# DoRA token embedding, ternary-weight attention and top-two mixture of experts

A Trainium2 kernel in raw Bass, and a series of changes to it. Each change is traced through the code, then its result is given.

The kernel runs three phases in turn, `embed`, `attend` and `experts`, each a block in which every engine has its own queue and counting semaphores order the queues. `embed` gathers token rows into `H` on the `gpsimd` queue, streams the table in 32 chunks through four `W` buffers to form the column norms, and rounds the four attention weights into `wT`. `attend` pipelines 32 sequences, with steps for norm, fit, projection, scores, output and routing on different sequences at once, and stores its rows to `x2_dram`. `experts` computes a slot for each token and choice, then runs 71 blocks of 256 rows (16 shared, 39 routed, 16 shared) with alternating buffers, each fp32 operand split into a high and a low part for the matmuls. Counts such as `x_turned`, `xT_lo_done` and `h_done` rise by a fixed number per block, so each wait on them is an expression in the block number.

## The inputs

The reference program's inputs, by name, type and shape:

~~~text
x: int32 [32, 128]
L0_tok_weight: float32 [32000, 512]
L0_tok_lora_A: float32 [16, 32000]
L0_tok_lora_B: float32 [512, 16]
L0_tok_magnitude: float32 [512]
L0_attn_w_q: float32 [512, 512]
L0_attn_w_k: float32 [512, 512]
L0_attn_w_v: float32 [512, 512]
L0_attn_w_o: float32 [512, 512]
L0_ffn_Wr: float32 [8, 512]
L0_ffn_Wg: float32 [8, 352, 512]
L0_ffn_Wu: float32 [8, 352, 512]
L0_ffn_Wd: float32 [8, 512, 352]
L0_ffn_Wsg: float32 [704, 512]
L0_ffn_Wsu: float32 [704, 512]
L0_ffn_Wsd: float32 [512, 704]
~~~

## The kernel

This version passes the check below. Parts that the changes do not touch are left out, as marked.

~~~python
from contextlib import ExitStack
import concourse.bass as bass
from concourse import mybir
F32 = mybir.dt.float32
F32R = mybir.dt.float32r
BF16 = mybir.dt.bfloat16
I32 = mybir.dt.int32
U32 = mybir.dt.uint32
ALU = mybir.AluOpType
ACT = mybir.ActivationFunctionType
X_AXIS = mybir.AxisListType.X
P = 128
SEQS, T = 32, 128
D = 512
KT = D // P
HEADS, DH = 16, 32
GROUPS = P // DH
PER_GROUP = HEADS // GROUPS
VOCAB, RANK = 32000, 16
LORA_SCALE = 2.0
EXPERTS, TOP = 8, 2
LN_EPS = 1e-5
QUANT_MIN = 1e-5
QMAX = 127.0
ROUNDER = 1.5 * 2.0**23
CHUNK = 1000
CHUNKS = VOCAB // CHUNK
HALF = CHUNK // 2
SEQ_GROUP = 4
assert CHUNKS == SEQS
def after(eng, semaphore, value):
    if not isinstance(value, int) or value > 0:
        eng.wait_ge(semaphore, value)
def row(tile, i):
    return tile[:, bass.ds(i, 1), :].rearrange("p a d -> p (a d)")
def embed(nc, ids, table, table_t, lora_a, lora_a_t, lora_b_t, magnitude_t, attn_ws, H, wT, w_scale, S_bc, ident, ones):
    with ExitStack() as ctx:
        def sb(name, shape, dt=F32):
            return ctx.enter_context(nc.sbuf_tensor(name, shape, dt))
        def ps(name, shape):
            return ctx.enter_context(nc.psum_tensor(name, shape, F32))
        def sem(name):
            return ctx.enter_context(nc.semaphore(name))
        ids_i = sb("ids_i", [P, SEQS], I32)
        ids_f = sb("ids_f", [P, SEQS])
        wrap = sb("wrap", [P, SEQS])
        rows_i = sb("rows_i", [P, SEQS], I32)
        a_rows = sb("a_rows", [P, SEQS, DH])
        a_group = sb("a_group", [P, P])
        a_group_t = sb("a_group_t", [P, P])
        b_rep = sb("b_rep", [P, D])
        b_f = sb("b_f", [96, D])
        b_split = sb("b_split", [96, D], F32R)
        a_f = sb("a_f", [64, 4, CHUNK])
        a_split = [sb(f"a_split{i}", [96, CHUNK], F32R) for i in range(2)]
        W = sb("W", [P, 4, KT, CHUNK])
        part = sb("part", [P, 2, KT])
        total = sb("total", [P, KT])
        root = sb("root", [P, KT])
        half = sb("half", [P, KT])
        mag = sb("mag", [P, KT])
        col_scale = sb("col_scale", [P, KT])
        diag = sb("diag", [P, KT, P])
        w_sum = sb("w_sum", [P, 4])
        w_inv = sb("w_inv", [P, 4])
        norm_ps = [ps(f"norm_ps{i}", [P, 2, 512]) for i in range(2)]
        lora_ps = [ps(f"lora_ps{i}", [P, 512]) for i in range(2)]
        turn_ps = ps("turn_ps", [P, 512])
        misc_ps = ps("misc_ps", [P, 512])
        ids_in, ids_step = sem("ids_in"), sem("ids_step")
        rows_zeroed, operands_zeroed, const_ready, id_zero = sem("rows_zeroed"), sem("operands_zeroed"), sem("const_ready"), sem("id_zero")
        b_in = sem("b_in")
        gathered, rows_ready = sem("gathered"), sem("rows_ready")
        a_in = [sem(f"a_in{i}") for i in range(4)]
        w_in = [sem(f"w_in{i}") for i in range(4)]
        attn_in = sem("attn_in")
        b_hi, b_lo, a_hi, a_lo = sem("b_hi"), sem("b_lo"), sem("a_hi"), sem("a_lo")
        normed, added, squared, part_added, lora_free = sem("normed"), sem("added"), sem("squared"), sem("part_added"), sem("lora_free")
        grouped, group_turned, group_copied, lora_done = sem("grouped"), sem("group_turned"), sem("group_copied"), sem("lora_done")
        w_abs, w_tot, w_scaled, w_step = sem("w_abs"), sem("w_tot"), sem("w_scaled"), sem("w_step")
        rooted, scaled, diagonal, spread, norm_out = sem("rooted"), sem("scaled"), sem("diagonal"), sem("spread"), sem("norm_out")
        block = ctx.enter_context(nc.Block())
        trips = CHUNKS // 4
        w_f = [H[:, SEQS - (4 - n) * KT:SEQS - (3 - n) * KT, :] for n in range(4)]
        table_t_v = table_t.rearrange("(k p) v -> p k v", p=P)
        @block.sync
        def _(sp):
            sp.dma_start(ids_i[:, :], ids).then_inc(ids_in, 16)
            sp.wait_ge(operands_zeroed, 3)
            for r in range(3):
                sp.dma_start(b_f[32 * r:32 * r + RANK, :], lora_b_t).then_inc(b_in, 16)
            for j in range(GROUPS):
                sp.dma_start(b_rep[DH * j:DH * j + RANK, :], lora_b_t).then_inc(b_in, 16)
            sp.dma_start(mag[:, :], magnitude_t).then_inc(b_in, 16)
            sp.sem_inc(squared, 4 * KT)
            sp.sem_inc(a_lo, 4)
            with sp.Fori(0, trips) as g:
                for q in range(4):
                    c = g * 4 + q
                    sp.wait_ge(a_lo, c + 1)
                    for r in range(2):
                        sp.dma_start(a_f[32 * r:32 * r + RANK, q, :], lora_a[:, bass.ds(c * CHUNK, CHUNK)]).then_inc(a_in[q], 16)
                    sp.wait_ge(squared, (c + 1) * KT)
                    sp.dma_start(W[:, q, :, :], table_t_v[:, :, bass.ds(c * CHUNK, CHUNK)]).then_inc(w_in[q], 16)
        @block.gpsimd
        def _(pool):
            pool.memset(ident[:, :], 0.0).then_inc(id_zero, 1)
            pool.memset(ones[:, :], 1.0).then_inc(const_ready, 1)
            pool.memset(a_rows[:, :, :], 0.0).then_inc(rows_zeroed, 1)
            pool.memset(half[:, :], 0.5).then_inc(const_ready, 1)
            pool.wait_ge(id_zero, 1)
            pool.affine_select(out=ident[:, :], in_=ident[:, :], compare_op=ALU.not_equal, fill=1.0, base=0,
                               pattern=[[-1, P]], channel_multiplier=1).then_inc(const_ready, 1)
            pool.wait_ge(ids_step, 5)
            pool.wait_ge(rows_zeroed, 1)
            for i in range(SEQS):
                if i == SEQS - 4 * KT:
                    pool.wait_ge(w_step, 12)
                at = bass.IndirectOffsetOnAxis(ap=rows_i[:, i:i + 1], axis=0)
                pool.indirect_dma_start(out=H[:, i, :], out_offset=None, in_=table, in_offset=at).then_inc(gathered, 16)
                pool.indirect_dma_start(out=a_rows[:, i, 0:RANK], out_offset=None, in_=lora_a_t, in_offset=at).then_inc(gathered, 16)
                if i % SEQ_GROUP == SEQ_GROUP - 1:
                    pool.wait_ge(gathered, 32 * (i + 1))
                    pool.sem_inc(rows_ready, 1)
            pool.wait_ge(part_added, 2 + CHUNKS)
            pool.tensor_tensor(root[:, :], total[:, :], half[:, :], ALU.pow).then_inc(rooted, 1)
        @block.scalar
        def _(act):
            for n in range(4):
                act.dma_start(w_f[n], attn_ws[n].rearrange("(k p) c -> p k c", p=P)).then_inc(attn_in, 16)
            act.sem_inc(added, 2)
            act.wait_ge(attn_in, 16 * 4)
            for n in range(4):
                act.activation(wT[n][:, :, :], w_f[n], ACT.Abs, accum_out=w_sum[:, n:n + 1]).then_inc(w_abs, 1)
            act.wait_ge(b_in, 16 * 8)
            act.activation(b_split[:, :], b_f[:, :], ACT.Copy, scale=LORA_SCALE).then_inc(b_hi, 1)
            def high_part(c, g, q):
                act.wait_ge(a_in[q], (g + 1) * 32)
                act.wait_ge(normed, (c + 1) * KT)
                act.activation(a_split[q % 2][0:64, :], a_f[:, q, :], ACT.Copy).then_inc(a_hi, 1)
            def squares(c, q, first, last):
                for k in range(first, last):
# ... lines 143 to 164 left out
        def _(dve):
            dve.memset(b_f[:, :], 0.0).then_inc(operands_zeroed, 1)
            dve.memset(b_rep[:, :], 0.0).then_inc(operands_zeroed, 1)
            dve.memset(a_f[:, :, :], 0.0).then_inc(operands_zeroed, 1)
            dve.memset(total[:, :], 0.0).then_inc(const_ready, 1)
            dve.sem_inc(part_added, 2)
            dve.wait_ge(ids_in, 16)
            dve.tensor_copy(ids_f[:, :], ids_i[:, :]).then_inc(ids_step, 1)
            dve.wait_ge(ids_step, 1)
            dve.tensor_scalar(wrap[:, :], ids_f[:, :], 0.0, float(VOCAB), ALU.is_lt, ALU.mult).then_inc(ids_step, 1)
            dve.wait_ge(ids_step, 2)
            dve.tensor_tensor(ids_f[:, :], ids_f[:, :], wrap[:, :], ALU.add).then_inc(ids_step, 1)
            dve.wait_ge(ids_step, 3)
            dve.tensor_scalar(ids_f[:, :], ids_f[:, :], 0.0, float(VOCAB - 1), ALU.max, ALU.min).then_inc(ids_step, 1)
            dve.wait_ge(ids_step, 4)
            dve.tensor_copy(rows_i[:, :], ids_f[:, :]).then_inc(ids_step, 1)
            dve.wait_ge(b_hi, 1)
            dve.scalar_tensor_tensor(out=b_split[32:64, :], in0=b_f[32:64, :], scalar=LORA_SCALE, in1=b_split[32:64, :].bitcast(F32),
                                     op0=ALU.mult, op1=ALU.subtract).then_inc(b_lo, 1)
            def low_part(c, q):
                dve.wait_ge(a_hi, c + 1)
                dve.tensor_tensor(a_split[q % 2][64:96, :], a_f[0:32, q, :], a_split[q % 2][0:32, :].bitcast(F32),
                                  ALU.subtract).then_inc(a_lo, 1)
            def add_products(c, g, q, first, last):
                for k in range(first, last):
# ... lines 190 to 198 left out
            def group_rows(g):
                dve.wait_ge(rows_ready, g + 1)
                after(dve, group_turned, g)
                dve.tensor_scalar(a_group[:, :].rearrange("p (s r) -> p s r", s=SEQ_GROUP), a_rows[:, bass.ds(g * SEQ_GROUP, SEQ_GROUP), :],
# ... lines 203 to 206 left out
            def trip(g, last):
# ... lines 208 to 218 left out
                add_part(g * 4 + 3, 3)
            dve.wait_ge(const_ready, 4)
            low_part(0, 0)
            dve.wait_ge(w_tot, 1)
# ... lines 223 to 226 left out
            for n in range(4):
                dve.tensor_scalar(w_f[n], w_f[n], w_inv[:, n:n + 1], ROUNDER, ALU.mult, ALU.add).then_inc(w_step, 1)
            for n in range(4):
                dve.wait_ge(w_step, n + 1)
                dve.tensor_scalar(w_f[n], w_f[n], -ROUNDER, 1.0, ALU.add, ALU.min).then_inc(w_step, 1)
            for n in range(4):
                dve.wait_ge(w_step, 4 + n + 1)
                dve.tensor_scalar(wT[n][:, :, :], w_f[n], -1.0, None, ALU.max).then_inc(w_step, 1)
            group_rows(0)
            with dve.Fori(0, trips - 1) as g:
# ... lines 237 to 247 left out
        def _(pe):
            pe.sem_inc(normed, 2 * KT)
            pe.sem_inc(lora_free, 2)
            pe.wait_ge(const_ready, 4)
            pe.wait_ge(b_lo, 1)
            def products(c, q):
                pe.wait_ge(a_lo, 4 + c + 1)
                for k in range(KT):
                    pe.wait_ge(added, c * KT + k + 1)
# ... lines 257 to 291 left out
def attend(nc, router_t, x2_dram, H, wT, w_scale, S_bc, ident, ones, gate_values, gate_experts):
    with ExitStack() as ctx:
        def sb(name, shape, dt=F32):
            return ctx.enter_context(nc.sbuf_tensor(name, shape, dt))
        def pair(name, shape, dt=F32):
            return [sb(f"{name}{i}", shape, dt) for i in range(2)]
        def ps(name, shape, dt=F32):
            return ctx.enter_context(nc.psum_tensor(name, shape, dt))
        def sem(name):
            return ctx.enter_context(nc.semaphore(name))
# ... lines 302 to 323 left out
        QT = pair("QT", [P, KT, T])
        K_T = sb("K_T", [P, KT, T])
        KTx = pair("KTx", [P, KT, GROUPS, T])
        VX = pair("VX", [P, HEADS, DH + 1])
# ... lines 328 to 353 left out
        S = ps("S", [P, GROUPS, 512])
# ... lines 355 to 371 left out
        FIRST, LAST = -2, SEQS + 2
        LOOP_FROM, LOOP_TO = 6, SEQS - 2
        PROBS_BANK = (1, 0, 2, 1)
        def steps(eng, body):
            def run(k, odd):
                body(Live(k, odd, -2), Live(k, odd, -1), Live(k, odd, 0), Live(k, odd, 1), Live(k, odd, 2), Live(k, odd, 3))
# ... lines 378 to 385 left out
        def _(sp):
            sp.dma_start(wr[:, :, :], router_t.rearrange("(k p) e -> p k e", p=P)).then_inc(w_in, 16)
            def body(norm, fit, proj, score, out, route):
                if route.yes:
                    sp.wait_ge(x2_done, route.next)
                    sp.dma_start(x2_dram[bass.ds(route.i * T, T), :], x2[route.b][:, :]).then_inc(x2_out[route.b], 16)
            steps(sp, body)
            for b in range(2):
                sp.wait_ge(x2_out[b], 16 * SEQS // 2)
# ... lines 395 to 410 left out
            def body(norm, fit, proj, score, out, route):
                if norm.yes:
                    pool.tensor_tensor(row(H, norm.i), row(H, norm.i), S_bc[:, :], ALU.mult).then_inc(rows_scaled, 1)
                    pool.wait_ge(rows_scaled, norm.next)
                if fit.yes:
                    pool.wait_ge(dequant_done, fit.next)
                    after(pool, spread_done, fit.i - 1)
                    pool.tensor_tensor(diag[fit.b][:, :], ident[:, :], dequant[fit.b][:, 0:1].to_broadcast([P, P]), ALU.mult).then_inc(diag_done, 1)
                    pool.wait_ge(diag_done, fit.next)
                if proj.yes:
                    pool.wait_ge(K_scaled, proj.next)
                    after(pool, scores_done, (proj.i - 1) * GROUPS)
                    for n, j in enumerate((1, 3)):
                        at = slice(DH * j, DH * (j + 1))
                        pool.tensor_tensor(KTx[proj.b][at, :, j, :], K_T[at, :, :], ones[at, :].unsqueeze(1).to_broadcast([DH, KT, T]),
                                           ALU.mult).then_inc(KTx_odd, 1)
                        pool.wait_ge(KTx_odd, proj.i * 2 + n + 1)
                if norm.yes:
                    pool.wait_ge(moments_done, norm.next)
                    after(pool, y_done, norm.i)
                    pool.tensor_tensor(rstd[norm.b][:, 0:1], moments[norm.b][:, 1:2], eps[:, :], ALU.add).then_inc(eps_added, 1)
                    pool.wait_ge(eps_added, norm.next)
                    pool.tensor_tensor(rstd[norm.b][:, 1:2], rstd[norm.b][:, 0:1], minus_half[:, :], ALU.pow).then_inc(rstd_done, 1)
                    pool.wait_ge(rstd_done, norm.next)
                if out.yes:
                    pool.wait_ge(moments2_done, out.next)
                    pool.tensor_tensor(rstd2[:, 0:1], moments2[:, 1:2], eps[:, :], ALU.add).then_inc(eps2_added, 1)
                    pool.wait_ge(eps2_added, out.next)
                    after(pool, x2_done, out.i)
                    pool.tensor_tensor(rstd2[:, 1:2], rstd2[:, 0:1], minus_half[:, :], ALU.pow).then_inc(rstd2_done, 1)
                    pool.wait_ge(rstd2_done, out.next)
            steps(pool, body)
        @block.scalar
        def _(act):
            def body(norm, fit, proj, score, out, route):
                if fit.yes:
                    act.wait_ge(quant_done, fit.next)
                    after(act, xq_done, fit.i - 1)
                    act.activation(z[fit.b][:, :], y[fit.b][:, :], ACT.Copy, bias=ROUNDER, scale=quant[fit.b][:, 0:1]).then_inc(z_done, 1)
                if route.yes:
                    act.wait_ge(x2_turned, route.next)
                    after(act, logits_done, route.i)
                    act.activation(x2T[:, :, :], bank[1][:, :].rearrange("p (k t) -> p k t", k=KT), ACT.Copy).then_inc(x2T_done, 1)
                if proj.yes:
                    act.wait_ge(v_done, proj.next)
                    act.wait_ge(v_scaled, proj.next)
                    after(act, heads_done, (proj.i - 1) * GROUPS)
                    act.activation(VX[proj.b][:, :, 0:DH], bank[3][:, :].rearrange("p (h d) -> p h d", h=HEADS), ACT.Copy,
                                   scale=v_scale[proj.b][:, 0:1]).then_inc(V_done, 1)
                if out.yes:
                    act.wait_ge(quant2_done, out.next)
                    after(act, aq_done, out.i)
                    act.activation(z2[:, :], attn[:, :], ACT.Copy, bias=ROUNDER, scale=quant2[:, 0:1]).then_inc(z2_done, 1)
                if proj.yes:
                    act.wait_ge(K_scaled, proj.next)
                    after(act, scores_done, (proj.i - 1) * GROUPS)
                    for j in (0, 2):
                        at = slice(DH * j, DH * (j + 1))
                        act.activation(KTx[proj.b][at, :, j, :], K_T[at, :, :], ACT.Copy).then_inc(KTx_even, 1)
                if out.yes:
                    act.wait_ge(aq_turned, out.next)
                    after(act, projected, out.i)
                    act.activation(aqT[:, :, :], bank[0].bitcast(BF16)[:, 0:D].rearrange("p (k t) -> p k t", k=KT), ACT.Copy).then_inc(aqT_done, 1)
                if score.yes:
                    act.wait_ge(neg_turned, score.next)
                    after(act, shifted, score.i * GROUPS)
                    act.activation(negmax_t[:, :], bank[1][:, 0:P], ACT.Copy).then_inc(neg_t_done, 1)
                    for n in range(2):
                        act.wait_ge(shifted, score.i * GROUPS + 2 * n + 2)
                        after(act, prob_turned, score.i * GROUPS)
                        act.activation(prob[:, 2 * n:2 * n + 2, :], S[:, 2 * n:2 * n + 2, :], ACT.Exp).then_inc(exp_done, 1)
                if route.yes:
                    act.wait_ge(neg_logit_done, route.next)
                    after(act, gate_done, route.i)
                    act.activation(e_logit[:, :], bank[3][:, 0:EXPERTS], ACT.Exp, bias=neg_logit[:, 0:1], accum_out=e_sum[:, 0:1]).then_inc(e_done, 1)
                if score.yes:
                    for j in range(GROUPS):
                        act.wait_ge(prob_turned, score.i * GROUPS + j + 1)
                        after(act, heads_done, score.i * GROUPS)
                        act.activation(probT[:, j, :], bank[PROBS_BANK[j]][:, :], ACT.Copy).then_inc(probT_done, 1)
                if fit.yes:
                    act.wait_ge(xq_turned, fit.next)
                    after(act, v_done, fit.i - 1)
                    act.activation(xqT[fit.b][:, :, :], bank[0].bitcast(BF16)[:, 0:D].rearrange("p (k t) -> p k t", k=KT), ACT.Copy).then_inc(xqT_done, 1)
                    act.wait_ge(spread_done, fit.next)
                    after(act, K_scaled, fit.i)
                    act.activation(scale_bc[:, :], bank[3][:, 0:T], ACT.Copy).then_inc(scale_bc_done, 1)
            steps(act, body)
        @block.vector
        def _(dve):
# ... lines 501 to 509 left out
            def body(norm, fit, proj, score, out, route):
# ... lines 511 to 548 left out
                if out.yes:
                    dve.wait_ge(z2_done, out.next)
                    dve.tensor_scalar(aq[:, :], z2[:, :], -ROUNDER, None, ALU.add).then_inc(aq_done, 1)
                if score.yes:
                    row_maxima(2)
# ... lines 554 to 557 left out
                    dve.scalar_tensor_tensor(out=negmax[:, HEADS:2 * HEADS], in0=rowmax[:, :], scalar=-1.0, in1=negmax[:, 0:HEADS].bitcast(F32),
                                             op0=ALU.mult, op1=ALU.subtract).then_inc(neg_lo, 1)
                if norm.yes:
                    carry(rows_scaled, norm.next)
# ... lines 562 to 568 left out
                if fit.yes:
                    dve.wait_ge(z_done, fit.next)
                    after(dve, xq_turned, fit.i - 1)
                    dve.tensor_scalar(xq[fit.b][:, :], z[fit.b][:, :], -ROUNDER, None, ALU.add).then_inc(xq_done, 1)
                    dve.wait_ge(dequant_done, fit.next)
                    after(dve, V_done, fit.i - 1)
# ... lines 575 to 582 left out
                if norm.yes:
                    dve.wait_ge(rstd_done, norm.next)
                    after(dve, z_done, norm.i - 1)
                    dve.tensor_scalar(y[norm.b][:, :], row(H, norm.i), moments[norm.b][:, 0:1], rstd[norm.b][:, 1:2], ALU.subtract, ALU.mult).then_inc(y_done, 1)
                if out.yes:
                    carry(stats2_done, out.next)
# ... lines 589 to 597 left out
                if out.yes:
                    dve.wait_ge(rstd2_done, out.next)
                    after(dve, x2_out[out.b], (out.i // 2) * 16 if isinstance(out.i, int) else (out.i - out.b) * 8)
                    dve.tensor_scalar(x2[out.b][:, :], row(H, out.i), moments2[:, 0:1], rstd2[:, 1:2], ALU.subtract, ALU.mult).then_inc(x2_done, 1)
                if route.yes:
                    dve.wait_ge(e_done, route.next)
# ... lines 604 to 729 left out
ROUTED_F = 352
F_TILES = ((0, 128), (128, 128), (256, 96))
UP_COLS = KT * 2 * ROUTED_F
DOWN_COLS = len(F_TILES) * D
PACKED = UP_COLS + DOWN_COLS
PIECES = ((0, UP_COLS // 2), (UP_COLS // 2, UP_COLS), (UP_COLS, PACKED))
BLOCK = 2 * P
TOKENS = SEQS * T
SHARED_BLOCKS = TOKENS // BLOCK
ROUTED_BLOCKS = TOP * TOKENS // BLOCK + EXPERTS - 1
SLOT_TILES = ROUTED_BLOCKS * BLOCK // P
def experts(nc, packed, x2_dram, slot_token, y_dram, out, H, ident, ones, gate_values, gate_experts):
    with ExitStack() as ctx:
        def sb(name, shape, dt=F32):
            return ctx.enter_context(nc.sbuf_tensor(name, shape, dt))
        def ps(name, shape, dt=F32):
            return ctx.enter_context(nc.psum_tensor(name, shape, dt))
        def sem(name):
            return ctx.enter_context(nc.semaphore(name))
# ... lines 749 to 769 left out
        E, SE = EXPERTS, EXPERTS * SEQS
# ... lines 771 to 788 left out
        below = sb("below", [P, P])
        xT_ps = ps("xT_ps", [P, KT, BLOCK])
        up_ps = [ps(f"up_ps{j}", [P, 512]) for j in range(3)]
        down_ps = [ps(f"down_ps{j}", [P, 512]) for j in range(2)]
# ... lines 793 to 795 left out
        stage_in = [sem(f"stage_in{i}") for i in range(3)]
        w_hi_done = [sem(f"w_hi_done{i}") for i in range(3)]
        w_lo_done = [sem(f"w_lo_done{i}") for i in range(3)]
        rows_in = [sem(f"rows_in{i}") for i in range(2)]
        rows_gathered = [sem(f"rows_gathered{i}") for i in range(2)]
        x_turned, xT_hi_done, xT_lo_done = sem("x_turned"), sem("xT_hi_done"), sem("xT_lo_done")
        up_done, silu_done, h_done, h_hi_done, h_lo_done = sem("up_done"), sem("silu_done"), sem("h_done"), sem("h_hi_done"), sem("h_lo_done")
        down_done, y_taken, y_stored = sem("down_done"), sem("y_taken"), sem("y_stored")
        comb_in = [sem(f"comb_in{i}") for i in range(2)]
        combined, out_stored = sem("combined"), sem("out_stored")
        block = ctx.enter_context(nc.Block())
        B_FROM = SHARED_BLOCKS
        C_FROM = B_FROM + ROUTED_BLOCKS
        N = C_FROM + SHARED_BLOCKS
        LAST_W = ROUTED_BLOCKS + 1
        assert (C_FROM - B_FROM) % 2 == 1 and B_FROM % 2 == 0
        def w_of(n, kind):
            return 0 if kind == "A" else LAST_W if kind == "C" else n - (B_FROM - 1)
        def w_buffer(odd, kind):
            return (odd + 1) % 2 if kind == "B" else 0
        def each_block(eng, body):
            body(0, 0, "A", None, "A")
            body(1, 1, "A", "A", "A")
            with eng.Fori(0, (B_FROM - 4) // 2) as m:
                for u in range(2):
                    body(m * 2 + (2 + u), u, "A", "A", "A")
            body(B_FROM - 2, 0, "A", "A", "A")
            body(B_FROM - 1, 1, "A", "A", "B")
            body(B_FROM, 0, "B", "A", "B")
            body(B_FROM + 1, 1, "B", "B", "B")
            with eng.Fori(0, (ROUTED_BLOCKS - 5) // 2) as m:
                for u in range(2):
                    body(m * 2 + (B_FROM + 2 + u), u, "B", "B", "B")
            body(C_FROM - 3, 0, "B", "B", "B")
            body(C_FROM - 2, 1, "B", "B", "B")
            body(C_FROM - 1, 0, "B", "B", "C")
            body(C_FROM, 1, "C", "B", "C")
            with eng.Fori(0, (SHARED_BLOCKS - 2) // 2) as m:
                for u in range(2):
                    body(m * 2 + (C_FROM + 1 + u), u % 2, "C", "C", "C")
            body(N - 1, 0, "C", "C", None)
        @block.sync
        def _(sp):
            def load_weights(w, expert):
                for piece, (a, b) in enumerate(PIECES):
                    after(sp, w_lo_done[piece], w)
                    sp.dma_start(w_stage[:, a:b], packed[bass.ds(expert, 1), :, a:b].rearrange("e p c -> (e p) c")).then_inc(stage_in[piece], 16)
            def load_rows(n, odd, first):
                after(sp, x_turned, n - 1)
                for r in range(2):
                    sp.dma_start(xr[odd][:, r, :], x2_dram[bass.ds((n - first) * BLOCK + r * P, P), :]).then_inc(rows_in[odd], 16)
            def block_weights(r):
                load_weights(r + 1, sp.value_load(block_expert[0:1, bass.ds(r, 1)], min_val=0, max_val=EXPERTS - 1))
            def store_rows(r):
                sp.wait_ge(y_taken, (r + B_FROM + 1) * 2)
                sp.dma_start(y_dram[bass.ds(r * BLOCK, BLOCK), :].rearrange("(a p) d -> p a d", p=P), y[:, :, :]).then_inc(y_stored, 16)
            load_rows(0, 0, 0)
# ... lines 853 to 880 left out
            sp.wait_ge(out_stored, 16 * SEQS)
            sp.wait_ge(y_stored, 16 * ROUTED_BLOCKS)
        @block.gpsimd
        def _(pool):
            pool.iota(expert_no, pattern=[[1, E], [0, SEQS]], base=0, channel_multiplier=0, allow_small_or_imprecise_dtypes=True).then_inc(made, 1)
            pool.iota(block_no, pattern=[[1, ROUTED_BLOCKS], [0, E]], base=0, channel_multiplier=0, allow_small_or_imprecise_dtypes=True).then_inc(made, 1)
            pool.iota(token_i[:, :], pattern=[[T, SEQS]], base=0, channel_multiplier=1).then_inc(made, 1)
            pool.memset(nothing, 0).then_inc(made, 1)
            pool.memset(zeros, 0.0).then_inc(made, 1)
            pool.memset(below[:, :], 1.0).then_inc(masked, 1)
            pool.wait_ge(masked, 1)
            pool.affine_select(out=below[:, :], in_=below[:, :], compare_op=ALU.is_gt, fill=0.0, base=0, pattern=[[1, P]],
                               channel_multiplier=-1).then_inc(masked, 1)
            pool.wait_ge(table_zeroed, 16)
            pool.wait_ge(plan, 1)
            for t in range(TOP):
                for i in range(SEQS):
                    pool.indirect_dma_start(out=slot_token, out_offset=bass.IndirectOffsetOnAxis(ap=table_i[:, t * SEQS + i:t * SEQS + i + 1], axis=0),
                                            in_=token_i[:, i:i + 1], in_offset=None).then_inc(scattered, 16)
            pool.wait_ge(scattered, 16 * TOP * SEQS)
            pool.dma_start(slot_tokens[:, :], slot_token.rearrange("(p c) x -> p (c x)", p=P)).then_inc(table_in, 16)
            pool.wait_ge(table_in, 16)
            for r in range(ROUTED_BLOCKS):
                n = B_FROM + r
                pool.wait_ge(x_turned, n - 1)
                for a in range(2):
                    pool.indirect_dma_start(out=xr[n % 2][:, a, :], out_offset=None, in_=x2_dram,
                                            in_offset=bass.IndirectOffsetOnAxis(ap=slot_tokens[:, 2 * r + a:2 * r + a + 1], axis=0)).then_inc(rows_gathered[n % 2], 16)
            pool.wait_ge(y_stored, 16 * ROUTED_BLOCKS)
            for i in range(SEQS):
                after(pool, combined, (i - 1) * TOP)
                for t in range(TOP):
                    pool.indirect_dma_start(out=comb[i % 2][:, t, :], out_offset=None, in_=y_dram,
                                            in_offset=bass.IndirectOffsetOnAxis(ap=slot_i[:, t * SEQS + i:t * SEQS + i + 1], axis=0)).then_inc(comb_in[i % 2], 16)
        @block.scalar
        def _(act):
            def turned_hi(n, odd):
                act.wait_ge(x_turned, n + 1)
                after(act, up_done, (n - 1) * 3)
                act.activation(xT_hi[odd][:, :, :], xT_ps[:, :, :], ACT.Copy).then_inc(xT_hi_done, 1)
            def weights_hi(w, piece, buffer):
                a, b = PIECES[piece]
                act.wait_ge(stage_in[piece], (w + 1) * 16)
                act.activation(w_hi[buffer][:, a:b], w_stage[:, a:b], ACT.Copy).then_inc(w_hi_done[piece], 1)
            def take_y(n, kind):
                if kind == "B":
                    act.wait_ge(down_done, n * 2 + 2)
                    after(act, y_stored, (n - B_FROM) * 16)
                    act.activation(y[:, 1, :], down_ps[1][:, :], ACT.Copy).then_inc(y_taken, 1)
            def body(n, odd, kind, kind_before, kind_after):
                if kind_after:
                    turned_hi(n + 1, 1 - odd)
                new = kind_after == "B" or (kind, kind_after) == ("B", "C")
                w = w_of(n + 1, kind_after) if new else None
                buffer = w_buffer(1 - odd, kind_after) if new else None
                if new:
                    act.wait_ge(up_done, n * 3)
                    weights_hi(w, 0, buffer)
                    weights_hi(w, 1, buffer)
                for j, (_, f) in enumerate(F_TILES):
                    act.wait_ge(up_done, n * 3 + j + 1)
                    after(act, h_done, (n - 1) * 3 + j + 1)
                    act.activation(act_g[0:f, j, :], up_ps[j][0:f, 0:BLOCK], ACT.Silu).then_inc(silu_done, 1)
                    act.wait_ge(h_done, n * 3 + j + 1)
                    after(act, down_done, (n - 1) * 2)
                    act.activation(h_hi[odd][0:f, j, :], h[0:f, j, :], ACT.Copy).then_inc(h_hi_done, 1)
                take_y(n - 1, kind_before)
                if new:
                    act.wait_ge(down_done, n * 2)
                    weights_hi(w, 2, buffer)
            turned_hi(0, 0)
            for piece in range(3):
                weights_hi(0, piece, 0)
            each_block(act, body)
        @block.vector
        def _(dve):
            dve.wait_ge(made, 5)
            step = 0
            def did(ins):
                nonlocal step
                step += 1
                ins.then_inc(counted, 1)
                dve.wait_ge(counted, step)
            for t in range(TOP):
                choice = gate_experts[:, :, t].unsqueeze(1).to_broadcast([P, E, SEQS])
                did(dve.tensor_tensor(hot[t], expert_no, choice, ALU.is_equal))
            did(dve.tensor_tensor(chosen, hot[0], hot[1], ALU.add))
            dve.wait_ge(masked, 3)
            sums = route_ps[:, 0:2 * SE].rearrange("p (a e s) -> p a e s", a=2, e=E)
            did(dve.tensor_copy(before, sums[:, 0]))
            did(dve.tensor_copy(in_seq, sums[:, 1]))
            for e in range(E):
                did(dve.tensor_tensor_scan(upto[:, e, :], in_seq[:, e, :], zeros[:, e, :], 0.0, ALU.add, ALU.add))
            did(dve.tensor_scalar(count[:, 0, :], upto[:, :, SEQS - 1], float(BLOCK - 1), None, ALU.add))
            did(dve.tensor_copy(count_i[:, 0, :], count[:, 0, :]))
            did(dve.tensor_scalar(count_i[:, 0, :], count_i[:, 0, :], BLOCK.bit_length() - 1, None, ALU.logical_shift_right))
            did(dve.tensor_copy(blocks[:, 0, :], count_i[:, 0, :]))
            did(dve.tensor_tensor_scan(ends[:, 0, :], blocks[:, 0, :], zeros[:, 0, 0:E], 0.0, ALU.add, ALU.add))
            did(dve.tensor_tensor(block_no, block_no, ends[:, 0, :].unsqueeze(1).to_broadcast([P, ROUTED_BLOCKS, E]), ALU.is_ge))
            did(dve.tensor_reduce(block_f[:, 0, :], block_no, X_AXIS, ALU.add))
            did(dve.tensor_scalar(block_f[:, 0, :], block_f[:, 0, :], float(E - 1), None, ALU.min))
            dve.tensor_copy(block_expert[:, :], block_f[:, 0, :]).then_inc(blocks_known, 1)
            did(dve.tensor_tensor(starts[:, 0, :], ends[:, 0, :], blocks[:, 0, :], ALU.subtract))
            did(dve.tensor_scalar(starts[:, 0, :], starts[:, 0, :], float(BLOCK), None, ALU.mult))
            did(dve.tensor_tensor(upto, upto, in_seq, ALU.subtract))
            did(dve.tensor_tensor(upto, upto, before, ALU.add))
            did(dve.tensor_tensor(upto, upto, starts[:, 0, :].unsqueeze(2).to_broadcast([P, E, SEQS]), ALU.add))
            for t in range(TOP):
                did(dve.tensor_tensor(hot[t], hot[t], upto, ALU.mult))
                did(dve.tensor_reduce(slot_f[:, 0, t * SEQS:(t + 1) * SEQS], hot[t].rearrange("p e s -> p s e"), X_AXIS, ALU.add))
            did(dve.tensor_copy(slot_i[:, :], slot_f[:, 0, :]))
            did(dve.tensor_scalar(tile_i[:, 0, :], slot_i[:, :], P.bit_length() - 1, None, ALU.logical_shift_right))
            did(dve.tensor_copy(tile_f[:, 0, :], tile_i[:, 0, :]))
            did(dve.tensor_scalar(tile_f[:, 0, :], tile_f[:, 0, :], float(1 - P * SLOT_TILES), None, ALU.mult))
            did(dve.scalar_tensor_tensor(out=tile_f[:, 0, :], in0=slot_f[:, 0, :], scalar=float(SLOT_TILES), in1=tile_f[:, 0, :],
                                         op0=ALU.mult, op1=ALU.add))
            dve.tensor_copy(table_i[:, :], tile_f[:, 0, :]).then_inc(plan, 1)
            def turned_lo(n, odd):
                dve.wait_ge(xT_hi_done, n + 1)
                after(dve, up_done, (n - 1) * 3)
                dve.tensor_tensor(xT_lo[odd][:, :, :], xT_ps[:, :, :], xT_hi[odd][:, :, :].bitcast(F32), ALU.subtract).then_inc(xT_lo_done, 1)
            def weights_lo(w, piece, buffer):
                a, b = PIECES[piece]
                dve.wait_ge(w_hi_done[piece], w + 1)
                dve.tensor_tensor(w_lo[buffer][:, a:b], w_stage[:, a:b], w_hi[buffer][:, a:b].bitcast(F32), ALU.subtract).then_inc(w_lo_done[piece], 1)
            def take_y(n, kind):
                if kind == "B":
# ... lines 1008 to 1023 left out
            def body(n, odd, kind, kind_before, kind_after):
                if kind_after:
                    turned_lo(n + 1, 1 - odd)
                new = kind_after == "B" or (kind, kind_after) == ("B", "C")
                w = w_of(n + 1, kind_after) if new else None
                buffer = w_buffer(1 - odd, kind_after) if new else None
                if new:
                    weights_lo(w, 0, buffer)
                    weights_lo(w, 1, buffer)
                for j, (_, f) in enumerate(F_TILES):
                    dve.wait_ge(silu_done, n * 3 + j + 1)
                    after(dve, h_lo_done, (n - 1) * 3 + j + 1)
                    dve.tensor_tensor(h[0:f, j, :], act_g[0:f, j, :], up_ps[j][0:f, BLOCK:2 * BLOCK], ALU.mult).then_inc(h_done, 1)
                    dve.wait_ge(h_hi_done, n * 3 + j + 1)
                    dve.tensor_tensor(h_lo[odd][0:f, j, :], h[0:f, j, :], h_hi[odd][0:f, j, :].bitcast(F32), ALU.subtract).then_inc(h_lo_done, 1)
                take_y(n - 1, kind_before)
                if new:
                    weights_lo(w, 2, buffer)
                if kind == "C" and kind_before == "C":
                    dve.wait_ge(y_taken, n * 2)
                    if not isinstance(n, int) or n > C_FROM + 1:
                        for r in range(2):
                            combine((n - (C_FROM + 1)) * 2 + r, r)
# ... lines 1047 to 1055 left out
        def _(pe):
# ... lines 1057 to 1060 left out
            pe.matmul(route_ps[:, SE:2 * SE], ones[:, :], flat, start=True, stop=True).then_inc(masked, 1)
            def three(out, a_hi, a_lo, b_hi, b_lo, first, last):
                pe.matmul(out, a_hi, b_hi, start=first, stop=False)
                pe.matmul(out, a_hi, b_lo, start=False, stop=False)
                return pe.matmul(out, a_lo, b_hi, start=False, stop=last)
            def up(n, odd, w, buffer):
                pe.wait_ge(xT_lo_done, n + 1)
                pe.wait_ge(w_lo_done[0], w + 1)
                pe.wait_ge(w_lo_done[1], w + 1)
                for j, (start, f) in enumerate(F_TILES):
                    after(pe, h_done, (n - 1) * 3 + j + 1)
                    for half in range(2):
                        for k in range(KT):
                            c = k * 2 * ROUTED_F + half * ROUTED_F + start
                            mm = three(up_ps[j][0:f, half * BLOCK:(half + 1) * BLOCK], w_hi[buffer][:, c:c + f], w_lo[buffer][:, c:c + f],
                                       xT_hi[odd][:, k, :], xT_lo[odd][:, k, :], k == 0, k == KT - 1)
                    mm.then_inc(up_done, 1)
            def down(n, odd, w, buffer):
                pe.wait_ge(h_lo_done, n * 3 + 3)
                pe.wait_ge(w_lo_done[2], w + 1)
                for r in range(2):
                    after(pe, y_taken, n * 2)
# ... lines 1083 to 1087 left out
            def body(n, odd, kind, kind_before, kind_after):
                if kind_after:
                    turn(n + 1, 1 - odd, kind_after)
                up(n, odd, w_of(n, kind), w_buffer(odd, kind))
                if kind_before:
                    down(n - 1, 1 - odd, w_of(n - 1, kind_before), w_buffer(1 - odd, kind_before))
            def turn(n, odd, kind):
                if kind == "A":
                    pe.wait_ge(rows_in[odd], (n - odd) * 16 + 32)
                elif kind == "B":
                    pe.wait_ge(rows_gathered[odd], (n - B_FROM - odd) * 16 + 32)
                else:
                    pe.wait_ge(rows_in[odd], (n - C_FROM - (1 - odd)) * 16 + 32 + B_FROM * 16)
                after(pe, xT_lo_done, n)
                for r in range(2):
# ... lines 1103 to 1108 left out
def tower(nc, a, out):
    x2_dram = nc.dram_tensor("x2_rows", [TOKENS, D], F32, kind="Internal").ap()
    y_dram = nc.dram_tensor("slot_rows", [SLOT_TILES * P, D], F32, kind="Internal").ap()
    slot_token = nc.dram_tensor("slot_token", [SLOT_TILES * P, 1], I32, kind="Internal").ap()
    with ExitStack() as ctx:
        def sb(name, shape, dt=F32):
            return ctx.enter_context(nc.sbuf_tensor(name, shape, dt))
        H = sb("H", [P, SEQS, D])
        ident, ones = sb("ident", [P, P]), sb("ones", [P, P])
        gate_values, gate_experts = sb("gate_values", [P, SEQS, TOP]), sb("gate_experts", [P, SEQS, TOP])
        with ExitStack() as attention:
            wT = [attention.enter_context(nc.sbuf_tensor(f"wT_{n}", [P, KT, D], BF16)) for n in "qkvo"]
            w_scale = attention.enter_context(nc.sbuf_tensor("w_scale", [P, 4], F32))
            S_bc = attention.enter_context(nc.sbuf_tensor("S_bc", [P, D], F32))
# ... lines 1123 to 1126 left out
def kernel(x, L0_tok_weight, L0_tok_lora_A, L0_tok_lora_B, L0_tok_magnitude, L0_attn_w_q, L0_attn_w_k, L0_attn_w_v, L0_attn_w_o,
# ... lines 1128 to 1131 left out
    def turned(w):
        return np.ascontiguousarray(np.asarray(w).T)
# ... lines 1134 to 1157 left out
    inputs = {name: nc.dram_tensor(name, v.shape, mybir.dt.from_np(v.dtype), kind="ExternalInput").ap() for name, v in arrays.items()}
    out = nc.dram_tensor("out", (SEQS, T, D), F32, kind="ExternalOutput").ap()
# ... lines 1160 to 1163 left out
~~~

## The check

Each version is built for the chip and then run in the instruction-level simulator with its race detector on. The run must end, and the outputs must be finite and agree with the reference within bounds. A version can fail by a data race (a PSUM bank conflict among them), a semaphore race, a deadlock, NaN or inf, wrong values, a read of memory that it has not written, or a refusal by the build. The simulator fills memory that was never written with NaN and refuses most reads of bytes that still belong to an earlier tile.

## Change 1, to the kernel above

~~~diff
--- before.py
+++ after.py
@@ -815,18 +815,14 @@
             return (odd + 1) % 2 if kind == "B" else 0
         def each_block(eng, body):
             body(0, 0, "A", None, "A")
-            body(1, 1, "A", "A", "A")
-            with eng.Fori(0, (B_FROM - 4) // 2) as m:
+            with eng.Fori(0, (B_FROM - 2) // 2) as m:
                 for u in range(2):
-                    body(m * 2 + (2 + u), u, "A", "A", "A")
-            body(B_FROM - 2, 0, "A", "A", "A")
+                    body(m * 2 + (1 + u), (1 + u) % 2, "A", "A", "A")
             body(B_FROM - 1, 1, "A", "A", "B")
             body(B_FROM, 0, "B", "A", "B")
-            body(B_FROM + 1, 1, "B", "B", "B")
-            with eng.Fori(0, (ROUTED_BLOCKS - 5) // 2) as m:
+            with eng.Fori(0, (ROUTED_BLOCKS - 3) // 2) as m:
                 for u in range(2):
-                    body(m * 2 + (B_FROM + 2 + u), u, "B", "B", "B")
-            body(C_FROM - 3, 0, "B", "B", "B")
+                    body(m * 2 + (B_FROM + 1 + u), (1 + u) % 2, "B", "B", "B")
             body(C_FROM - 2, 1, "B", "B", "B")
             body(C_FROM - 1, 0, "B", "B", "C")
             body(C_FROM, 1, "C", "B", "C")
~~~

The change folds the peeled blocks `1`, `B_FROM - 2`, `B_FROM + 1` and `C_FROM - 3` of `each_block` into the two neighbouring `Fori` loops. Two things are to be checked: whether the loops run each folded block once, in order, with `odd` equal to the parity of `n`, and whether every wait in `body` is right at `n = 1` and `n = B_FROM + 1` with `n` a loop expression.

`B_FROM` is 16, `ROUTED_BLOCKS` 39 and `C_FROM` 55. The first loop makes 7 trips of two with `n` from 1 to 14, between blocks 0 and 15. The second makes 18 trips with `n` from 17 to 52, between blocks 16 and 53. Both begin at an odd block and `(1 + u) % 2` gives 1 and then 0, so `odd` is the parity of `n`. The folded blocks carry the same three kinds as the loops that take them in. Each block runs once and in order.

`after` drops a wait only for an integer that is not above 0, so a loop expression always emits it. At `n` = 1, `after(act, down_done, (n - 1) * 2)` comes to 0, and so does `after(pe, y_taken, n * 2)` for block 0. At `n` = 17, `after(act, y_stored, (n - B_FROM) * 16)` for block 16 comes to 0. A wait for at least 0 is met at once. Values such as `(n - 1) * 3 + j + 1` are positive and equal to those of the peeled blocks, so the order is kept.

Verdict: it passes the check.

Result: the version passed the check.

## Change 2, to the kernel above

~~~diff
--- before.py
+++ after.py
@@ -111,17 +111,33 @@
             pool.wait_ge(id_zero, 1)
             pool.affine_select(out=ident[:, :], in_=ident[:, :], compare_op=ALU.not_equal, fill=1.0, base=0,
                                pattern=[[-1, P]], channel_multiplier=1).then_inc(const_ready, 1)
-            pool.wait_ge(ids_step, 5)
-            pool.wait_ge(rows_zeroed, 1)
-            for i in range(SEQS):
+            def gather(i):
                 if i == SEQS - 4 * KT:
-                    pool.wait_ge(w_step, 12)
+                    pool.wait_ge(w_step, 8)
                 at = bass.IndirectOffsetOnAxis(ap=rows_i[:, i:i + 1], axis=0)
                 pool.indirect_dma_start(out=H[:, i, :], out_offset=None, in_=table, in_offset=at).then_inc(gathered, 16)
                 pool.indirect_dma_start(out=a_rows[:, i, 0:RANK], out_offset=None, in_=lora_a_t, in_offset=at).then_inc(gathered, 16)
-                if i % SEQ_GROUP == SEQ_GROUP - 1:
-                    pool.wait_ge(gathered, 32 * (i + 1))
-                    pool.sem_inc(rows_ready, 1)
+            def low_part(c):
+                pool.wait_ge(a_hi, c + 1)
+                pool.wait_ge(a_lo, 4 + c)
+                pool.tensor_tensor(a_split[c % 2][64:96, :], a_f[0:32, c % 4, :], a_split[c % 2][0:32, :].bitcast(F32),
+                                   ALU.subtract).then_inc(a_lo, 1)
+            pool.wait_ge(ids_step, 5)
+            pool.wait_ge(rows_zeroed, 1)
+            for i in range(SEQ_GROUP):
+                gather(i)
+            low_part(0)
+            pool.wait_ge(gathered, 32 * SEQ_GROUP)
+            pool.sem_inc(rows_ready, 1)
+            for c in range(CHUNKS):
+                if c + 1 < CHUNKS:
+                    low_part(c + 1)
+                i = c + SEQ_GROUP
+                if i < SEQS:
+                    gather(i)
+                    if i % SEQ_GROUP == SEQ_GROUP - 1:
+                        pool.wait_ge(gathered, 32 * (i + 1))
+                        pool.sem_inc(rows_ready, 1)
             pool.wait_ge(part_added, 2 + CHUNKS)
             pool.tensor_tensor(root[:, :], total[:, :], half[:, :], ALU.pow).then_inc(rooted, 1)
         @block.scalar
~~~

The change gives the `gpsimd` queue its own `low_part`, interleaves it with the gathers, and lowers the `w_step` wait from 12 to 8. Two things are to be checked: whether each chunk's rows 64 to 95 of `a_split` have one writer and one `a_lo` increment across `pool` and `dve`, and whether `w_step` at 8 follows the last read of `w_f` in the rows of `H` gathered next.

`dve` keeps its call `low_part(0, 0)`, so rows 64 to 95 of chunk 0 have two writers and `a_lo` rises twice, a fault in itself. `w_step` is 8 after the second of `dve`'s three loops; the third, counted 9 to 12, still reads `w_f`, so the wait alone does not cover the last read.

`pool`'s first subtraction takes 32 partitions of `a_f`, served by Q7 cores 0 and 1, and writes partitions 64 to 95. The earlier `affine_select` writes `ident`, whose partitions 64 to 79 belong to core 4. The Trainium skill's GPSIMD page says that consecutive Pool instructions are no barrier between cores. Only `const_ready` counts `affine_select`; `pool` waits for `ids_step`, `rows_zeroed`, `a_hi` and `a_lo`, the last met by `sp.sem_inc(a_lo, 4)`. `high_part`, which raises `a_hi`, waits for `a_in` and for `normed`, which `pe` raises by 8 ahead of its own `const_ready` wait.

Cores 0 and 4 can thus write the same 16 partitions together, which can corrupt data and hang the engine. This comes first: it stands at the first subtraction whatever `dve` has done, and row 16 is gathered only at `c` = 12.

Verdict: it fails with a data race.

Result: the version failed with a data race.

~~~text
RaceCondition: Serialization hazard (Pool instruction with Q7 core 4 writing SBUF partitions 64-79 then Pool instruction with Q7 core 0 writing SBUF partitions 64-79): the earlier instruction is Pool instruction #10 and engine Pool is only synchronized with Pool instructions through #7 when the current instruction issues; two Q7 cores both reading, or both writing, the same 16 SBUF partitions at the same time can corrupt data and hang the Pool engine (seen on trn2 hardware). Make the Pool engine wait for the earlier instruction's completion before it issues the current one.
Earlier instruction:
[cut]
~~~

## Change 3, to the kernel above

~~~diff
--- before.py
+++ after.py
@@ -954,6 +954,14 @@
             each_block(act, body)
         @block.vector
         def _(dve):
+            def turned_lo(n, odd):
+                dve.wait_ge(xT_hi_done, n + 1)
+                after(dve, up_done, (n - 1) * 3)
+                dve.tensor_tensor(xT_lo[odd][:, :, :], xT_ps[:, :, :], xT_hi[odd][:, :, :].bitcast(F32), ALU.subtract).then_inc(xT_lo_done, 1)
+            def weights_lo(w, piece, buffer):
+                a, b = PIECES[piece]
+                dve.wait_ge(w_hi_done[piece], w + 1)
+                dve.tensor_tensor(w_lo[buffer][:, a:b], w_stage[:, a:b], w_hi[buffer][:, a:b].bitcast(F32), ALU.subtract).then_inc(w_lo_done[piece], 1)
             dve.wait_ge(made, 5)
             step = 0
             def did(ins):
@@ -976,6 +984,7 @@
             did(dve.tensor_scalar(count_i[:, 0, :], count_i[:, 0, :], BLOCK.bit_length() - 1, None, ALU.logical_shift_right))
             did(dve.tensor_copy(blocks[:, 0, :], count_i[:, 0, :]))
             did(dve.tensor_tensor_scan(ends[:, 0, :], blocks[:, 0, :], zeros[:, 0, 0:E], 0.0, ALU.add, ALU.add))
+            turned_lo(0, 0)
             did(dve.tensor_tensor(block_no, block_no, ends[:, 0, :].unsqueeze(1).to_broadcast([P, ROUTED_BLOCKS, E]), ALU.is_ge))
             did(dve.tensor_reduce(block_f[:, 0, :], block_no, X_AXIS, ALU.add))
             did(dve.tensor_scalar(block_f[:, 0, :], block_f[:, 0, :], float(E - 1), None, ALU.min))
~~~

The change defines `turned_lo` and `weights_lo` at the top of the experts' `vector` queue as well and calls `turned_lo(0, 0)` amid the routing arithmetic. Two things are to be checked: whether the `xT_hi_done` wait there can be met before `dve` signals `blocks_known` and `plan`, and whether `xT_lo_done` rises exactly once per block over the whole queue.

Block 0's `xT_hi_done` comes from `turned_hi(0, 0)`, the first call on the `scalar` queue. It needs `x_turned` at 1, and `turn` for block 0 needs `rows_in[0]` at 32, from `load_rows(0, 0, 0)`. These waits name neither `blocks_known` nor `plan`, so the wait can be met.

`body` calls `turned_lo(n + 1, 1 - odd)`, which counts blocks from 1 up. Its first call needs `xT_hi_done` at 2, hence `x_turned` at 2, hence `turn` for block 1, which waits for `xT_lo_done` at 1. The passing kernel must therefore already count block 0 ahead of `each_block`, and the diff removes nothing.

The added call brings `xT_lo_done` to 1 early, and `after(pe, xT_lo_done, n)` lets `pe` turn block 1 into the only `xT_ps`. The second call for block 0 waits for `xT_hi_done` at 1, already met, and skips `up_done` at -3. It reads `xT_ps` with nothing to order it against those writes. The Trainium skill's PSUM page makes two engines on one bank and quadrant a collision that returns wrong data.

Verdict: it fails with a data race.

Result: the version failed with a data race.

~~~text
PsumBankConflict: PSUM bank conflict (core 0): DVE READ(xT_ps) and the earlier PE WRITE(xT_ps) both use PSUM bank 0, partitions 0-31, and nothing orders them: the earlier instruction is PE instruction #3453 and engine DVE is only synchronized with PE instructions through #3447. Two engines may not access one 2048-byte PSUM bank within the same 32-partition quadrant at the same time, reads included and whether or not their bytes overlap (here partitions 0-127 on PE and 0-127 on DVE): the bank is one single-ported RAM per partition and the hardware does not arbitrate. On trn2 the NEFF runs to completion and NRT reports TRAINIUM_NC_ERROR_TYPE_PSUM_COLLISION (NRT_EXEC_COMPLETED_WITH_ERR, code 1004), a colliding read can return corrupted data and a colliding Activation or DVE write is mostly dropped; measured for every pairing of a PE write, an Activation read or write and a DVE read or write in one block, clean across quadrants and across banks. Order the two with a semaphore wait, or put them on different banks. (neuron-cc's scheduler fences such pairs, in a pass concourse does not run; Tile serializes the accesses to each PSUM bank.)
[cut]
~~~
